# A change to a kernel

A Trainium2 kernel in Tile for eight cores. Each change is traced through the code before it is run; then its result is given, and at the end why.

## The inputs

From the reference program:

~~~python
kernel_name = 'mk_hybrid_d1_jaxref_r4_cc963f'
~~~

The reference program's inputs, by name, type and shape, before any split over the cores:

~~~text
L0_attn_a_x: bfloat16 [8, 512, 256]
L0_attn_a_w_qkv: bfloat16 [256, 768]
L0_attn_a_w_out: bfloat16 [256, 256]
L0_attn_a_pos_bias: bfloat16 [44, 16]
L0_attn_a_scale_embed: bfloat16 [44, 16]
L0_attn_a_if_gain: bfloat16 [16]
L0_attn_b_Wq: bfloat16 [256, 256]
L0_attn_b_bq: bfloat16 [256]
L0_attn_b_Wk: bfloat16 [256, 256]
L0_attn_b_bk: bfloat16 [256]
L0_attn_b_Wv: bfloat16 [256, 256]
L0_attn_b_bv: bfloat16 [256]
L0_attn_b_Wo: bfloat16 [256, 256]
L0_attn_b_bo: bfloat16 [256]
L0_ffn_enc_W: bfloat16 [256, 512]
L0_ffn_enc_b: bfloat16 [512]
L0_ffn_s2c_W: bfloat16 [512, 64]
L0_ffn_s2c_b: bfloat16 [64]
L0_ffn_rW1: bfloat16 [64, 64]
L0_ffn_rb1: bfloat16 [64]
L0_ffn_rW2: bfloat16 [64, 8]
L0_ffn_rb2: bfloat16 [8]
L0_ffn_We1: bfloat16 [8, 64, 256]
L0_ffn_be1: bfloat16 [8, 256]
L0_ffn_We2: bfloat16 [8, 256, 64]
L0_ffn_be2: bfloat16 [8, 64]
L0_ffn_c2s_W: bfloat16 [64, 512]
L0_ffn_c2s_b: bfloat16 [512]
L0_ffn_dec_W: bfloat16 [512, 256]
L0_ffn_dec_b: bfloat16 [256]
L0_ffn_ln_g: bfloat16 [256]
L0_ffn_ln_b: bfloat16 [256]
~~~

## The kernel

This version passes the check below. Lines that stand in the diff are not repeated here, as marked.

~~~python
import numpy as np
import ml_dtypes
import concourse.bass as bass
import concourse.tile as tile
from concourse import mybir
from concourse.kernels.custom_comms.mesh import tile_mesh_allgather_device
BF = mybir.dt.bfloat16
FH = mybir.dt.float16
F32 = mybir.dt.float32
ALU = mybir.AluOpType
ACTF = mybir.ActivationFunctionType
AX = mybir.AxisListType
NEG = -1e38
# ... lines 14 to 19 stand in the diff
    return bass.AP(ap.tensor, ap.offset, [list(ap.ap[0])] + [list(d) for d in dims])
def const_table():
    t = np.zeros((128, 1024), np.float32)
    p = np.arange(128)
    t[:, 0:128] = np.eye(128)
    t[:, 128:136] = (p[:, None] // 16) == np.arange(8)[None, :]
    t[:, 136:180] = np.where(p[:, None] < np.array(OFFS)[None, :], NEG, 0.0)
    t[:, 180:308] = np.where(np.arange(128)[None, :] > p[:, None], NEG, 0.0)
    t[:, 308:436] = np.where(np.arange(128)[None, :] < p[:, None], NEG, 0.0)
    for r in range(4):
        t[r, 436 + 128 * r:436 + 128 * r + 128] = 1.0
    return t[:, :948].astype(ml_dtypes.bfloat16)
def kernel(tc, ins, outs):
    nc = tc.nc
    out = outs[0]
    tab = const_table()
    ctab = nc.inline_tensor(np.ascontiguousarray(tab[:, :436]), name="ctab")
    btab = nc.inline_tensor(np.ascontiguousarray(tab[0:4, 436:]), name="btab")
    with (
# ... lines 39 to 50 stand in the diff
    def R(shape, tag, dt=BF, bufs=2):
# ... lines 52 to 59 stand in the diff
        pe.matmul(o, l, r, start=start, stop=stop, skip_group_check=True)
    def row(name, n, dst, eng=sp):
        d = ins[name]
        d = d[tuple(slice(None) for _ in d.shape)]
        eng.dma_start(out=dst, in_=bass.AP(d.tensor, d.offset, [[0, 1], [1, n]]))
    xb = W([128, 4, 256], "xb")
    xin = ins["L0_attn_a_x"][0, :, :].rearrange("(i p) c -> p i c", p=128)
    sp.dma_start(out=xb[:, 0, :], in_=xin[:, 0, :])
    cst = W([128, 436], "cst")
    act.dma_start(out=cst[:], in_=ctab[:, :])
    wqkv = W([128, 2, 768], "wqkv")
    sp.dma_start(out=wqkv[:], in_=ins["L0_attn_a_w_qkv"][:, :].rearrange("(k p) c -> p k c", p=128))
    ident = cst[:, 0:128]
    se = W([44, 16], "se")
    act.dma_start(out=se[:], in_=ins["L0_attn_a_scale_embed"][:, :])
    sp.dma_start(out=xb[:, 1:4, :], in_=xin[:, 1:4, :])
    pb = W([128, 704], "pb")
    pbd = ins["L0_attn_a_pos_bias"][:, :]
    act.dma_start(out=pb[:], in_=bass.AP(pbd.tensor, pbd.offset, [[0, 128], [1, 704]]))
    IB = W([17, 704], "IB")
    sp.dma_start(out=IB[16:17, :], in_=bass.AP(pbd.tensor, pbd.offset, [[0, 1], [1, 704]]))
    gainb = W([128, 16], "gainb")
    gd = ins["L0_attn_a_if_gain"][:]
    sp.dma_start(out=gainb[:], in_=bass.AP(gd.tensor, gd.offset, [[0, 128], [1, 16]]))
    wout = W([128, 2, 256], "wout")
    sp.dma_start(out=wout[:], in_=ins["L0_attn_a_w_out"][:, :].rearrange("(k p) c -> p k c", p=128))
# ... lines 86 to 93 stand in the diff
    We1 = W([65, 8, 256], "We1")
    rW1 = W([65, 64], "rW1")
    rW2 = W([65, 8], "rW2")
    We2 = W([128, 16, 64], "We2")
    c2sW = W([64, 512], "c2sW")
    decW = W([128, 4, 256], "decW")
    encb = W([4, 128], "encb")
    c2sb = W([4, 128], "c2sb")
    be2r = W([1, 512], "be2r")
    decb = W([1, 256], "decb")
    colb = W([64, 1], "colb")
    blk = W([4, 512], "blk")
# ... lines 106 to 137 stand in the diff
    dve.tensor_copy(identh[:], ident)
    ones = W([128, 128], "ones")
    blockones = blk[:]
    cmask = cst[:, 180:308]
    cmaskT = cst[:, 308:436]
    xnT = W([128, 2, 608], "xnT", FH)
    qT = W([128, 2, 512], "qT", FH)
    kTe = W([128, 2, 608], "kTe", FH)
    kTo = W([128, 2, 610], "kTo", FH)
    dve.memset(xnT[:, :, 0:96], 0.0)
    dve.memset(kTe[:, :, 0:96], 0.0)
    dve.memset(kTo[:, :, 0:98], 0.0)
    prod = [W([128, 41, PW], "prod%d" % c, FH) for c in range(2)]
    vaug = [W([128, 16, 17], "vaug%d" % i, FH) for i in range(4)]
    v96 = [W([128, 16, 17], "v96_%d" % i, FH) for i in range(4)]
    mT = W([17, 640], "mT")
    cont = [W([65, 128], "cont%d" % i, FH) for i in range(3)]
    rhid = [W([65, 128], "rhid%d" % i, FH) for i in range(2)]
# ... lines 156 to 299 stand in the diff
        mm(ps[:, 512:16 * J], ident, bmt[:, 512:16 * J], True, False)
        for jj in list(range(41)) + far_of[i]:
# ... lines 302 to 328 stand in the diff
            first = True
            for jj in js:
                for c in range(2):
                    mm(ps[:, jj * 16 + 8 * c:jj * 16 + 8 * c + 8], prod[c][:, jj, p0 + jj:p0 + jj + 128], Wj[:, jj, :], first, False)
# ... lines 333 to 347 stand in the diff
            mm(o[:, 17 * h:17 * h + 17], V(AT[i][:, h:h + 1], [16, 128]), vaug[i][:, h, :], False, i == 0)
# ... lines 349 to 459 stand in the diff
            for g in range(4):
                o = ps[:, 128 * g:128 * g + 128]
# ... lines 462 to 473 stand in the diff
        nmp = nmps[i % 2]
        pitch = L if i < 2 else 512
        ng = (4, 2, 1, 1)[i]
        units = [(tuple(range(g0, g0 + ng)), (r0, r0 + 1)) for g0 in range(0, 4, ng) for r0 in (0, 2)]
        def masked(bt, n, mask):
# ... lines 479 to 487 stand in the diff
                    c0 = pitch * (b * len(gs) + a)
                    mm(bt[:, c0:c0 + L], qTb[32 * r:32 * r + 32, g, t0:t0 + 128],
                       kTb[32 * r:32 * r + 32, g, 0:L], False, True)
            if ng > 1:
                src = V(bt[:], [512, 2], [pitch, ng], [1, L])
                dst = V(nmp[:, gs[0], rs[0], 16:17], [32, 2], [128, ng])
# ... lines 494 to 582 stand in the diff
        sp.dma_start(out=out[r, :, :].rearrange("(i p) c -> p i c", p=128), in_=every[:, r, :].rearrange("p (i c) -> p i c", i=4))
~~~

## The check

Each version is built for the chip and then run in the instruction-level simulator with its race detector on. The run must end, and the outputs must be finite and agree with the reference within bounds. A version can fail by a data race, a semaphore race, a deadlock, NaN or inf, wrong values, a read of memory that it has not written, or a refusal by the build. The simulator fills memory that was never written with NaN and refuses most reads of bytes that still belong to an earlier tile. Tile gives a tile its slot at its first write; tiles of one tag take their slots in the order in which the code first writes them, while other ready work may be reordered; a deadlock over slots is found when the kernel is built.

## Change 1, to the kernel above

~~~diff
--- before.py
+++ after.py
@@ -14,6 +14,61 @@
 OFFS = list(range(41)) + [128, 96, 384]
 EPS = 1e-5
 PW = 424
+class Sched:
+    def __init__(self, pools):
+        self.pools = {k: [0.0] * n for k, n in pools.items()}
+        self.eng = {}
+        self.ev = {}
+        self.tasks = []
+        self.end = 0.0
+        self.prio = 0
+    def spawn(self, gen, prio=None):
+        t = [gen, self.prio if prio is None else prio, self.end, None]
+        self.step(t)
+    def step(self, t):
+        try:
+            t[3] = next(t[0])
+            if t not in self.tasks:
+                self.tasks.append(t)
+        except StopIteration:
+            if t in self.tasks:
+                self.tasks.remove(t)
+    def done(self, *key):
+        self.ev[key] = self.end
+    def free(self, pool):
+        self.pools[pool].append(self.end)
+    def run(self):
+        while self.tasks:
+            moved = False
+            for t in list(self.tasks):
+                if isinstance(t[3], list):
+                    if all(k in self.ev for k in t[3]):
+                        t[2] = max([t[2]] + [self.ev[k] for k in t[3]])
+                        self.end, self.prio = t[2], t[1]
+                        self.step(t)
+                        moved = True
+            if moved:
+                continue
+            cands = []
+            for n, t in enumerate(self.tasks):
+                if isinstance(t[3], list):
+                    continue
+                e, want = t[3][0], (t[3][2] or "").split() if len(t[3]) > 2 else ()
+                if not all(self.pools[k] for k in want):
+                    continue
+                st = max([t[2], self.eng.get(e, 0.0)] + [min(self.pools[k]) for k in want])
+                cands.append((st, t[1], n, t))
+            assert cands, [(t[1], t[3]) for t in self.tasks]
+            m = min(c[0] for c in cands)
+            st, _, _, t = min((c for c in cands if c[0] <= m + 0.25), key=lambda c: (c[1], c[0], c[2]))
+            req = t[3]
+            for k in (req[2] or "").split() if len(req) > 2 else ():
+                self.pools[k].remove(min(self.pools[k]))
+            self.eng[req[0]] = st + req[1]
+            self.end = st + req[1] + (req[3] if len(req) > 3 else 0.15)
+            t[2] = self.end
+            self.prio = t[1]
+            self.step(t)
 def input_shard_spec():
     return {"L0_attn_a_x": (("core_a", "core_b", "hbm"), None, None)}
 def V(ap, *dims):
@@ -39,12 +94,12 @@
         tc.sbuf_pool(name="wp", bufs=1) as wp,
         tc.sbuf_pool(name="rot", bufs=2) as rp,
         tc.psum_pool(name="big", bufs=2) as bigp,
-        tc.psum_pool(name="acc", bufs=1) as accp,
-        tc.psum_pool(name="small", bufs=3) as smp,
+        tc.psum_pool(name="small", bufs=4) as smp,
         tc.tile_pool(name="dram", bufs=1, space=bass.MemoryType.DRAM) as dp,
     ):
-        body(tc, nc, ins, out, ctab, btab, wp, rp, bigp, accp, smp, dp)
-def body(tc, nc, ins, out, ctab, btab, wp, rp, bigp, accp, smp, dp):
+        with tc.manual_schedule():
+            body(tc, nc, ins, out, ctab, btab, wp, rp, bigp, smp, dp)
+def body(tc, nc, ins, out, ctab, btab, wp, rp, bigp, smp, dp):
     pe, dve, act, pool, sp = nc.tensor, nc.vector, nc.scalar, nc.gpsimd, nc.sync
     def W(shape, name, dt=BF, tag=None):
         return wp.tile(shape, dt, name=name, tag=tag or name)
@@ -52,8 +107,8 @@
         return rp.tile(shape, dt, name=tag, tag=tag, bufs=bufs)
     def big():
         return bigp.tile([128, 1024], F32, name="bigt", tag="bigt")
-    def acc():
-        return accp.tile([128, 512], F32, name="acct", tag="acct")
+    S = Sched({"big": 2, "sm": 4, "ffn": 2, "hx": 2, "xn": 3, "xt": 3, "oo": 2, "Pa": 1, "Pb": 2})
+    done, free, spawn = S.done, S.free, S.spawn
     def small(dt=F32):
         return smp.tile([128, 512 if dt == F32 else 1024], dt, name="smallt", tag="smallt")
     def mm(o, l, r, start, stop):
@@ -86,8 +141,11 @@
     AT = [W([128, 2688], "AT%d" % i, FH) for i in range(3)]
     AT = AT + [AT[0]]
     dsh = [dp.tile([128, 1168], FH, name="dsh%d" % i) for i in range(4)]
+    x2 = [W([128, 256], "x2_%d" % i, F32) for i in range(4)]
     Wn = {}
-    for n in "qkvo":
+    for n, k in (("q", 2), ("k", 3)):
+        Wn[n] = (x2[k][:].bitcast(BF).rearrange("p (k c) -> p k c", k=2), W([1, 256], "bb" + n))
+    for n in "vo":
         Wn[n] = (W([128, 2, 256], "Wb" + n), W([1, 256], "bb" + n))
     encW = W([128, 2, 512], "encW")
     s2cW = W([128, 4, 64], "s2cW")
@@ -106,32 +164,54 @@
     lng = W([128, 256], "lng")
     lnb = W([128, 256], "lnb")
     def late_loads():
+        yield "S", 0.6, None, 3.0
         sp.dma_start(out=encW[:], in_=ins["L0_ffn_enc_W"][:, :].rearrange("(k p) c -> p k c", p=128))
+        yield "S", 0.6, None, 3.0
         sp.dma_start(out=encb[:], in_=ins["L0_ffn_enc_b"][:].rearrange("(k p) -> k p", p=128))
+        yield "S", 0.6, None, 3.0
         sp.dma_start(out=blk[:], in_=btab[:, :])
+        yield "S", 0.6, None, 3.0
         sp.dma_start(out=s2cW[:], in_=ins["L0_ffn_s2c_W"][:, :].rearrange("(k p) c -> p k c", p=128))
         d = ins["L0_ffn_s2c_b"][:]
         with nc.allow_non_contiguous_dma(reason="tiny"):
+            yield "S", 0.6, None, 3.0
             sp.dma_start(out=colb[:], in_=bass.AP(d.tensor, d.offset, [[1, 64], [1, 1]]))
+        yield "S", 0.6, None, 3.0
         sp.dma_start(out=We1[0:64, :, :], in_=ins["L0_ffn_We1"][:, :, :].rearrange("e m h -> m e h"))
+        yield "S", 0.6, None, 3.0
         row("L0_ffn_be1", 2048, We1[64:65, :, :].rearrange("p e h -> p (e h)"))
+        yield "S", 0.6, None, 3.0
         sp.dma_start(out=rW1[0:64, :], in_=ins["L0_ffn_rW1"][:, :])
+        yield "S", 0.6, None, 3.0
         row("L0_ffn_rb1", 64, rW1[64:65, :])
+        yield "S", 0.6, None, 3.0
         sp.dma_start(out=rW2[0:64, :], in_=ins["L0_ffn_rW2"][:, :])
+        yield "S", 0.6, None, 3.0
         row("L0_ffn_rb2", 8, rW2[64:65, :])
+        yield "S", 0.6, None, 3.0
         sp.dma_start(out=We2[:], in_=ins["L0_ffn_We2"][:, :, :].rearrange("e (k p) m -> p (e k) m", p=128))
+        yield "S", 0.6, None, 3.0
         row("L0_ffn_be2", 512, be2r[:])
+        yield "S", 0.6, None, 3.0
         sp.dma_start(out=c2sW[:], in_=ins["L0_ffn_c2s_W"][:, :])
+        yield "S", 0.6, None, 3.0
         sp.dma_start(out=c2sb[:], in_=ins["L0_ffn_c2s_b"][:].rearrange("(k p) -> k p", p=128))
+        yield "S", 0.6, None, 3.0
         sp.dma_start(out=decW[:], in_=ins["L0_ffn_dec_W"][:, :].rearrange("(k p) c -> p k c", p=128))
+        yield "S", 0.6, None, 3.0
         row("L0_ffn_dec_b", 256, decb[:])
+        done("loads1")
         for nm, t in (("L0_ffn_ln_g", lng), ("L0_ffn_ln_b", lnb)):
             d = ins[nm][:]
+            yield "S", 0.6, None, 3.0
             sp.dma_start(out=t[:], in_=bass.AP(d.tensor, d.offset, [[0, 128], [1, 256]]))
         for n in "qkvo":
             t, b = Wn[n]
-            sp.dma_start(out=t[:], in_=ins["L0_attn_b_W" + n][:, :].rearrange("(k p) c -> p k c", p=128))
+            yield "S", 0.6, None, 3.0
+            sp.dma_start(out=t if n in "qk" else t[:], in_=ins["L0_attn_b_W" + n][:, :].rearrange("(k p) c -> p k c", p=128))
+            yield "S", 0.6, None, 3.0
             row("L0_attn_b_b" + n, 256, b[:])
+        done("loads")
     identh = W([128, 128], "identh", FH)
     mhalf = W([128, 1], "mhalf", F32)
     pool.memset(mhalf[:], -0.5)
@@ -156,144 +236,230 @@
     nmps = [W([128, 4, 4, 32], "nmp%d" % i) for i in range(2)]
     twos = W([1, 1], "twos")
     def memsets_a():
+        yield "V", 0.2
         dve.memset(mT[:], 1.0)
         dve.memset(mT[0:16, 512:640], NEG)
+        yield "G", 0.6
         for i in range(4):
             pool.memset(vaug[i][:, :, 16:17], 1.0)
             pool.memset(v96[i][:, :, 16:17], 1.0)
+        yield "G", 1.2
         pool.memset(AT[0][:].bitcast(F32), 0.0)
         for i in range(4):
+            yield "S", 0.6
             sp.dma_start(out=dsh[i][:], in_=AT[0][:, 0:1168])
-    def memsets_b():
         for i in range(1, 3):
+            yield "G", 1.2
             pool.memset(AT[i][:].bitcast(F32), 0.0)
+        done("AT")
+        yield "V", 0.2
         dve.memset(ones[:], 1.0)
         dve.memset(twos[:], 2.0)
+        yield "G", 0.5
         for t in cont + rhid:
             pool.memset(t[64:65, :], 1.0)
+        yield "G", 0.6
         for t in nmps:
             pool.memset(t[:].bitcast(F32), 0.0)
+        done("memsets")
     serep = W([44, 8, 16], "serep")
-    dve.tensor_copy(serep[:], V(se[:], [0, 8], [1, 16]))
-    ps = small(BF)
-    pe.transpose(ps[:, 0:44], serep[:].rearrange("p a b -> p (a b)"), ident[0:44, 0:44])
     seT = W([128, 44], "seT", F32)
-    dve.tensor_scalar(seT[:], ps[:, 0:44], 0.25, 0.25, ALU.mult, ALU.add)
     Wj = W([128, 44, 8], "Wj", FH)
-    bm = cst[:, 128:136]
-    dve.tensor_tensor(Wj[:], V(seT[:], [1, 44], [0, 8]), V(bm, [0, 44], [1, 8]), ALU.mult)
-    dve.tensor_copy(IB[0:16, :].rearrange("p (j h) -> p j h", h=16), V(ident[0:16, 0:16], [0, 44], [1, 16]))
     BM0 = W([128, 704], "BM0")
-    dve.tensor_tensor(BM0[:].rearrange("p (j h) -> p j h", h=16), pb[:].rearrange("p (j h) -> p j h", h=16),
-                      V(cst[:, 136:180], [1, 44], [0, 16]), ALU.add)
+    def weights_a():
+        yield "V", 0.2
+        dve.tensor_copy(serep[:], V(se[:], [0, 8], [1, 16]))
+        yield "P", 0.1, "sm"
+        ps = small(BF)
+        pe.transpose(ps[:, 0:44], serep[:].rearrange("p a b -> p (a b)"), ident[0:44, 0:44])
+        yield "V", 0.6
+        dve.tensor_scalar(seT[:], ps[:, 0:44], 0.25, 0.25, ALU.mult, ALU.add)
+        free("sm")
+        bm = cst[:, 128:136]
+        dve.tensor_tensor(Wj[:], V(seT[:], [1, 44], [0, 8]), V(bm, [0, 44], [1, 8]), ALU.mult)
+        yield "V", 1.2
+        dve.tensor_tensor(BM0[:].rearrange("p (j h) -> p j h", h=16), pb[:].rearrange("p (j h) -> p j h", h=16),
+                          V(cst[:, 136:180], [1, 44], [0, 16]), ALU.add)
+        dve.tensor_copy(IB[0:16, :].rearrange("p (j h) -> p j h", h=16), V(ident[0:16, 0:16], [0, 44], [1, 16]))
+        done("wa")
     cb = W([64, 1], "cb", F32)
     def prep_ffn():
+        yield [("loads1",), ("memsets",)]
+        yield "P", 0.2, "sm"
         ps = small()
         for k in range(4):
             mm(ps[0:64, 0:1], s2cW[:, k, :], ones[:, 0:1], k == 0, k == 3)
+        yield "V", 0.13
         dve.tensor_scalar(cb[:], ps[0:64, 0:1], 0.5, colb[:, 0:1], ALU.mult, ALU.add)
+        free("sm")
+        done("cb")
+        yield "P", 1.1, "sm"
         ps = small()
         for k in range(4):
             mm(ps[0:1, 0:256], ones[:, 0:1], decW[:, k, :], k == 0, False)
         mm(ps[0:1, 0:256], twos[0:1, 0:1], decb[:], False, True)
+        yield "V", 0.7
         dve.tensor_copy(drow_hi[:], ps[0:1, 0:256])
         dve.tensor_tensor(drow_lo[:], ps[0:1, 0:256], drow_hi[:], ALU.subtract)
+        free("sm")
+        done("drow")
     drow_hi = W([1, 256], "drow_hi")
     drow_lo = W([1, 256], "drow_lo")
     Wp = {n: W([128, 2, 16, 32], "Wp" + n) for n in "qk"}
     brow = {n: W([1, 16, 32], "br" + n) for n in "qk"}
     def prep_b():
+        yield [("loads",)]
         for n in "qk":
             t = Wp[n]
+            yield "G", 0.5
             pool.memset(t[:].bitcast(F32), 0.0)
-            src = Wn[n][0][:].rearrange("p k (h d) -> p k h d", d=16)
+            src = Wn[n][0].rearrange("p k (h d) -> p k h d", d=16)
             for k in range(2):
+                yield "G", 0.34
                 pool.tensor_copy(t[:, k, :, 0:16], src[:, k, :, :])
             r = brow[n]
+            yield "G", 0.6
             pool.memset(r[:], 0.0)
             pool.tensor_copy(r[:, :, 0:16], Wn[n][1][:].rearrange("p (h d) -> p h d", d=16))
             if n == "k":
                 pool.memset(r[:, :, 16:17], 1.0)
+        yield "G", 0.3
         for i in range(4):
             pool.memset(vb[i][:, :, 16:17], 1.0)
+        done("pb")
     x1 = [W([128, 256], "x1_%d" % i, F32) for i in range(4)]
-    x2 = [W([128, 256], "x2_%d" % i, F32) for i in range(4)]
-    x3 = [W([128, 256], "x3_%d" % i, F32, tag="x1_%d" % i) for i in range(4)]
-    fin = W([128, 4, 256], "fin")
-    def ln_stats(src, eps):
+    x3 = x1
+    fin = xb
+    def ln_mv(src):
         st = R([128, 6], "lnst", F32, 3)
         dve.bn_stats(st[:], src)
-        mv = R([128, 2], "lnmv", F32, 3)
+        mv = R([128, 2], "lnmv", F32, 5)
         dve.bn_aggr(mv[:], st[:])
+        return mv
+    def ln_rs(mv, eps):
         ve = R([128, 1], "lnve", F32, 3)
         pool.tensor_scalar(ve[:], mv[:, 1:2], eps, 1.0, ALU.add, ALU.mult)
-        rs = R([128, 1], "lnrs", F32, 3)
+        rs = R([128, 1], "lnrs", F32, 5)
         pool.tensor_tensor(rs[:], ve[:], mhalf[:], ALU.pow)
-        return mv, rs
-    def ln(src):
-        mv, rs = ln_stats(src, EPS)
+        return rs
+    def ln(src, box):
+        yield "V", 0.45
+        mv = ln_mv(src)
+        yield "G", 0.66
+        rs = ln_rs(mv, EPS)
+        yield "V", 0.32, "xn"
         xn = R([128, 256], "xn", FH, 3)
         dve.tensor_scalar(xn[:], src, mv[:, 0:1], rs[:], ALU.subtract, ALU.mult)
-        return xn
-    def transpose2(xn, dst):
+        box.append(xn)
+    def transpose2(xn, dst, tok, box=None):
+        yield "P", 0.25, "sm xt" if tok == "xn" and dst is None else "sm"
         ps = small(FH)
         for k in range(2):
             pe.transpose(ps[:, 128 * k:128 * k + 128], xn[:, 128 * k:128 * k + 128], identh[:])
+        if tok:
+            free(tok)
+        if dst is None:
+            dst = R([128, 2, 128], "fxT", FH, 3)
+            box.append(dst)
+            dst = dst[:]
+        yield "A", 0.27
         act.copy(dst, ps[:, 0:256].rearrange("p (k t) -> p k t", k=2))
+        free("sm")
     def a_qkv(i):
         t0 = 128 * i
-        xn = ln(xb[:, i, :])
-        transpose2(xn, xnT[:, :, 96 + t0:96 + t0 + 128])
+        box = []
+        yield from ln(xb[:, i, :], box)
+        yield from transpose2(box[0], xnT[:, :, 96 + t0:96 + t0 + 128], "xn")
         xs = lambda k, a=0: xnT[:, k, 96 + t0 - a:96 + t0 - a + 128]
+        done("xnT", i)
+        yield "P", 0.9, "sm"
         ps = small()
         for m in range(4):
             for k in range(2):
                 mm(ps[:, 128 * m:128 * m + 128], wqkv[:, k, 128 * m:128 * m + 128], xs(k), m == 0 and k == 0, k == 1)
         pv = ps[:].rearrange("p (m t) -> p m t", m=4)
+        yield "A", 0.8
         act.copy(qT[:, :, t0:t0 + 128], pv[:, 0:2, :])
         act.copy(kTe[:, :, 96 + t0:96 + t0 + 128], pv[:, 2:4, :])
         act.copy(kTo[:, :, 97 + t0:97 + t0 + 128], pv[:, 2:4, :])
+        free("sm")
+        done("qk", i)
+        if i > 0:
+            yield [("xnT", i - 1)]
+        yield "P", 0.9, "sm"
         ps = small()
         for k in range(2):
             mm(ps[:, 0:256], xs(k), wqkv[:, k, 512:768], k == 0, k == 1)
         for k in range(2):
             mm(ps[:, 256:512], xs(k, 96), wqkv[:, k, 512:768], False, k == 1)
+        yield "A", 0.53
         act.copy(vaug[i][:, :, 0:16], ps[:, 0:256].rearrange("p (h d) -> p h d", d=16))
         act.copy(v96[i][:, :, 0:16], ps[:, 256:512].rearrange("p (h d) -> p h d", d=16))
+        free("sm")
+        done("v", i)
     far_of = {0: [42], 1: [41, 42], 2: [41, 42], 3: [41, 42, 43]}
     farp = {}
-    def a_prods(i):
+    def a_prods(i, lo, hi, eng, e):
         t0 = 128 * i
         p0 = 128 * (i % 3)
+        yield [("qk", k) for k in range(i + 1)] + ([("sl", 0), ("wa",)] if i == 3 else [])
         for c in range(2):
             q = qT[:, c, t0:t0 + 128]
-            for lo, hi, eng in ((0, 33, dve), (33, 41, pool)):
-                for par in range(2):
-                    js = [j for j in range(lo, hi) if j % 2 == par]
-                    n, j0 = len(js), js[0]
-                    o = V(prod[c][:, j0, p0:p0 + 1], [2 * PW, n], [1, 128])
-                    if par == 0:
-                        kk = kTe[:, c, 96 + t0 - j0:96 + t0 - j0 + 1]
-                    else:
-                        kk = kTo[:, c, 97 + t0 - j0:97 + t0 - j0 + 1]
-                    eng.tensor_tensor(o, V(q, [0, n], [1, 128]), V(kk, [-2, n], [1, 128]), ALU.mult)
-                    if i == 3:
-                        o = V(prod[c][:, j0, 384:385], [2 * PW, n], [1, 40])
-                        eng.tensor_tensor(o, V(q, [0, n], [1, 40]), V(kk, [-2, n], [1, 40]), ALU.mult)
-        for jj in far_of[i]:
-            fp = R([128, 2, 128], "farp%d" % jj, FH, 2)
-            d = OFFS[jj]
-            if jj == 42:
-                kk = kTe[:, :, t0:t0 + 128]
-            else:
-                kk = kTe[:, :, 96 + t0 - d:96 + t0 - d + 128]
-            pool.tensor_tensor(fp[:], qT[:, :, t0:t0 + 128], kk, ALU.mult)
-            farp[(i, jj)] = fp
+            for par in range(2):
+                js = [j for j in range(lo, hi) if j % 2 == par]
+                n, j0 = len(js), js[0]
+                yield e, 1.12
+                o = V(prod[c][:, j0, p0:p0 + 1], [2 * PW, n], [1, 128])
+                if par == 0:
+                    kk = kTe[:, c, 96 + t0 - j0:96 + t0 - j0 + 1]
+                else:
+                    kk = kTo[:, c, 97 + t0 - j0:97 + t0 - j0 + 1]
+                eng.tensor_tensor(o, V(q, [0, n], [1, 128]), V(kk, [-2, n], [1, 128]), ALU.mult)
+                if i == 3:
+                    yield e, 0.42
+                    o = V(prod[c][:, j0, 384:385], [2 * PW, n], [1, 40])
+                    eng.tensor_tensor(o, V(q, [0, n], [1, 40]), V(kk, [-2, n], [1, 40]), ALU.mult)
+        done("prods", i, e)
+        if e == "G":
+            if i >= 2:
+                yield [("tl", i - 2)]
+            for jj in far_of[i]:
+                yield "G", 0.63
+                fp = R([128, 2, 128], "farp%d" % jj, FH, 1 if jj == 43 else 2)
+                d = OFFS[jj]
+                if jj == 42:
+                    kk = kTe[:, :, t0:t0 + 128]
+                else:
+                    kk = kTe[:, :, 96 + t0 - d:96 + t0 - d + 128]
+                pool.tensor_tensor(fp[:], qT[:, :, t0:t0 + 128], kk, ALU.mult)
+                farp[(i, jj)] = fp
+            done("farp", i)
     farw = {}
+    def a_far(i, ps, nm):
+        fj = far_of[i]
+        lo, n = fj[0], len(fj)
+        ft = R([128, 3, 16], "ft", F32, 2)
+        dve.tensor_tensor(ft[:, 0:n, :], V(ps[:, lo * 16:lo * 16 + 1], [16, n], [1, 16]), V(nm[:], [0, n], [1, 16]), ALU.add)
+        free("big")
+        yield "A", 0.13
+        fe = R([128, 3, 16], "fe", FH, 2)
+        act.activation(fe[:, 0:n, :], ft[:, 0:n, :], ACTF.Exp)
+        yield [("v", i)] + ([("aout", i - 2)] if i >= 2 else [])
+        ws = []
+        for a, jj in enumerate(fj):
+            yield "G", 0.6
+            w = R([128, 16, 17], "farw%d" % jj, FH, 1 if jj == 43 else 2)
+            vv = v96[i] if jj == 42 else vaug[i - 1] if jj == 41 else vaug[0]
+            pool.tensor_tensor(w[:], V(fe[:, a, :], [1, 16], [0, 17]), vv[:], ALU.mult)
+            ws.append(w)
+        farw[i] = ws
+        done("far", i)
     def a_tlayout(i):
         t0 = 128 * i
         p0 = 128 * (i % 3)
         J = 44 if i == 3 else 43
+        yield [("prods", i, "V"), ("prods", i, "G"), ("farp", i), ("wa",)]
+        yield "P", 3.2, "big"
         ps = big()
         bmt = BM0 if i == 0 else pb
         mm(ps[:, 0:512], ident, bmt[:, 0:512], True, False)
@@ -302,27 +468,23 @@
             for c in range(2):
                 l = prod[c][:, jj, p0:p0 + 128] if jj < 41 else farp[(i, jj)][:, c, :]
                 mm(ps[:, jj * 16 + 8 * c:jj * 16 + 8 * c + 8], l, Wj[:, jj, :], False, True)
+        done("tl", i)
+        yield "V", 0.92
         nm = R([128, 16], "negm", BF, 2)
         dve.tensor_reduce(nm[:], V(ps[:], [1, 16], [16, J]), AX.X, ALU.max, negate=True)
+        spawn(a_far(i, ps, nm))
+        yield "P", 0.1, "sm"
         pt = small(BF)
         pe.transpose(pt[0:16, 0:128], nm[:], ident)
+        yield "A", 0.16
         act.copy(mT[0:16, t0:t0 + 128], pt[0:16, 0:128])
-        fj = far_of[i]
-        lo, n = fj[0], len(fj)
-        ft = R([128, 3, 16], "ft", F32, 2)
-        dve.tensor_tensor(ft[:, 0:n, :], V(ps[:, lo * 16:lo * 16 + 1], [16, n], [1, 16]), V(nm[:], [0, n], [1, 16]), ALU.add)
-        fe = R([128, 3, 16], "fe", FH, 2)
-        act.activation(fe[:, 0:n, :], ft[:, 0:n, :], ACTF.Exp)
-        ws = []
-        for a, jj in enumerate(fj):
-            w = R([128, 16, 17], "farw%d" % jj, FH, 2)
-            vv = v96[i] if jj == 42 else vaug[i - 1] if jj == 41 else vaug[0]
-            pool.tensor_tensor(w[:], V(fe[:, a, :], [1, 16], [0, 17]), vv[:], ALU.mult)
-            ws.append(w)
-        farw[i] = ws
+        free("sm")
+        done("mT", i)
     def a_slayout(i):
         s0 = 128 * i
         p0 = 128 * (i % 3)
+        yield [("mT", i)] + ([("mT", i + 1)] if i < 3 else [])
+        yield "P", 4.2, "big"
         ps = big()
         for b in range(2):
             js = range(0, 32) if b == 0 else range(32, 41)
@@ -333,15 +495,26 @@
                     first = False
         for jj in range(41):
             mm(ps[:, jj * 16:jj * 16 + 16], mT[:, s0 + jj:s0 + jj + 128], IB[:, jj * 16:jj * 16 + 16], False, True)
-        P = R([128, 656], "Pa", FH, 2)
+        done("sl", i)
+        yield "A", 0.6, "Pa"
+        P = R([128, 656], "Pa", FH, 1)
         act.activation(P[:], ps[:, 0:656], ACTF.Exp)
+        free("big")
+        if i == 3:
+            yield [("aout", 1)]
+        yield [("AT",)]
+        yield "S", 2.5, None, 5.0
         d = dsh[i][:]
         sp.dma_start(out=bass.AP(d.tensor, d.offset, [[1168, 128], [1, 656]]), in_=P[:])
+        free("Pa")
         for q in range(4):
             sp.dma_start(out=AT[i][32 * q:32 * q + 32, 512 * q:512 * q + 1152],
                          in_=bass.AP(d.tensor, d.offset + 32 * q * 1168, [[1152, 32], [1, 1152]]))
+        done("AT", i)
     def a_out(i):
-        o = acc()
+        yield [("AT", i), ("far", i), ("v", i)] + ([("AT", i - 1)] if i else [])
+        yield "P", 1.8, "sm"
+        o = small()
         for a, w in enumerate(farw[i]):
             mm(o[:, 0:272], ident, w[:].rearrange("p h d -> p (h d)"), a == 0, False)
         for h in range(16):
@@ -349,111 +522,186 @@
         if i > 0:
             for h in range(16):
                 mm(o[0:40, 17 * h:17 * h + 17], V(AT[i - 1][:, 2048 + h:2049 + h], [16, 40]), vaug[i - 1][:, h, :], False, True)
+        done("aout", i)
+        yield "V", 0.17
         ov = o[:, 0:272].rearrange("p (h d) -> p h d", d=17)
         rl = R([128, 16], "rl", F32, 2)
         dve.reciprocal(rl[:], ov[:, :, 16])
+        yield "G", 0.17
         pool.tensor_tensor(rl[:], rl[:], gainb[:], ALU.mult)
+        yield "V", 0.34, "oo"
         on = R([128, 256], "on", FH, 2)
         dve.tensor_tensor(on[:].rearrange("p (h d) -> p h d", d=16), ov[:, :, 0:16], V(rl[:], [1, 16], [0, 16]), ALU.mult)
+        free("sm")
         oT = R([128, 2, 128], "oT", FH, 2)
-        transpose2(on, oT[:])
+        yield from transpose2(on, oT[:], None)
+        yield "P", 0.5, "sm"
         ps = small()
         for k in range(2):
             mm(ps[:, 0:256], oT[:, k, :], wout[:, k, :], k == 0, k == 1)
+        free("oo")
+        yield "V", 0.34
         dve.tensor_tensor(x1[i][:], ps[:, 0:256], xb[:, i, :], ALU.add)
+        free("sm")
+        done("x1", i)
     nf = [0]
-    def ffn(xin, xout):
-        xn = ln(xin)
-        xt = R([128, 2, 128], "fxT", FH, 2)
-        transpose2(xn, xt[:])
+    def f_router(ct, rh, key, box):
+        yield "P", 0.15, "sm"
+        ps = small()
+        mm(ps[0:64, 0:128], rW1[:], ct[:], True, True)
+        yield "A", 0.16
+        act.activation(rh[0:64, :], ps[0:64, 0:128], ACTF.Tanh)
+        free("sm")
+        yield "P", 0.1, "sm"
+        ps = small()
+        mm(ps[:, 0:8], rh[:], rW2[:], True, True)
+        yield "V", 0.2
+        lg = R([128, 8], "lg", F32, 3)
+        dve.tensor_copy(lg[:], ps[:, 0:8])
+        free("sm")
+        m8 = R([128, 8], "m8", F32, 3)
+        dve.max(m8[:], lg[:])
+        yield "G", 0.15
+        nm = R([128, 1], "rnm", F32, 3)
+        pool.tensor_scalar(nm[:], m8[:, 0:1], -1.0, 0.0, ALU.mult, ALU.add)
+        yield "A", 0.2
+        ex = R([128, 8], "rex", F32, 3)
+        act.activation(ex[:], lg[:], ACTF.Exp, bias=nm[:])
+        yield "V", 0.45
+        gm = R([128, 8], "gm", F32, 3)
+        gs = R([128, 1], "gs", F32, 3)
+        dve.scalar_tensor_tensor(gm[:], lg[:], m8[:, 1:2], ex[:], ALU.is_ge, ALU.mult, accum_out=gs[:])
+        gr = R([128, 1], "gr", F32, 3)
+        dve.reciprocal(gr[:], gs[:])
+        gates = R([128, 8], "gates", F32, 3)
+        dve.tensor_scalar(gates[:], gm[:], gr[:], None, ALU.mult)
+        box.append(gates)
+        done("gates", key)
+    def f_relu(bt, h, key, b):
+        hf = h[:].rearrange("p a t -> p (a t)")
+        if b % 2 == 0:
+            yield "A", 0.48
+            act.activation(hf, bt[:], ACTF.Relu)
+        else:
+            yield "V", 0.6
+            dve.tensor_scalar(hf, bt[:], 0.0, None, ALU.max)
+        free("sm")
+        done("relu", key, b)
+    def f_xpb(xin, xpb, key):
+        yield "G", 0.63
+        pool.tensor_tensor(xpb[:], xin, lnb[:], ALU.add)
+        done("xpb", key)
+    def ffn(xin, xout, wait, key):
+        yield [wait, ("loads1",), ("cb",), ("drow",)]
+        yield "V", 0.45, "ffn"
+        mv = ln_mv(xin)
+        yield "G", 0.66
+        rs = ln_rs(mv, EPS)
+        yield "V", 0.32, "xn"
+        xn = R([128, 256], "xn", FH, 3)
+        dve.tensor_scalar(xn[:], xin, mv[:, 0:1], rs[:], ALU.subtract, ALU.mult)
+        tb = []
+        yield from transpose2(xn, None, "xn", tb)
+        xt = tb[0]
+        yield "P", 1.3, "sm"
         ps = small()
         mm(ps[:], encb[:], blockones, True, False)
         for m in range(4):
             for k in range(2):
                 mm(ps[:, 128 * m:128 * m + 128], encW[:, k, 128 * m:128 * m + 128], xt[:, k, :], False, k == 1)
+        free("xt")
+        yield "A", 0.48
         th = R([128, 4, 128], "th", FH, 2)
         act.activation(th[:].rearrange("p m t -> p (m t)"), ps[:], ACTF.Tanh, scale=0.5)
+        free("sm")
+        yield "P", 0.45, "sm"
         ps = small()
         for k in range(4):
             mm(ps[0:64, 0:128], s2cW[:, k, :], th[:, k, :], k == 0, k == 3)
+        yield "V", 0.26
         ct = cont[nf[0] % 3]
         rh = rhid[nf[0] % 2]
         nf[0] += 1
         dve.tensor_scalar(ct[0:64, :], ps[0:64, 0:128], 0.5, cb[:], ALU.mult, ALU.add)
-        ps = small()
-        mm(ps[0:64, 0:128], rW1[:], ct[:], True, True)
-        act.activation(rh[0:64, :], ps[0:64, 0:128], ACTF.Tanh)
+        free("sm")
+        box = []
+        spawn(f_router(ct, rh, key, box))
         hs = []
+        yield "P", 0.0, "hx"
         for b in range(4):
+            yield "P", 0.45, "sm"
             bt = small()
             for a in range(4):
                 e, mt = 2 * b + a // 2, a % 2
                 mm(bt[:, 128 * a:128 * a + 128], We1[:, e, 128 * mt:128 * mt + 128], ct[:], a == 0, a == 3)
-            h = R([128, 4, 128], "hexp", FH, 6)
-            hf = h[:].rearrange("p a t -> p (a t)")
-            if b % 2 == 0:
-                act.activation(hf, bt[:], ACTF.Relu)
-            else:
-                dve.tensor_scalar(hf, bt[:], 0.0, None, ALU.max)
+            h = R([128, 4, 128], "hexp", FH, 8)
             hs.append(h)
-        ps = small()
-        mm(ps[:, 0:8], rh[:], rW2[:], True, True)
-        lg = R([128, 8], "lg", F32, 2)
-        dve.tensor_copy(lg[:], ps[:, 0:8])
-        m8 = R([128, 8], "m8", F32, 2)
-        dve.max(m8[:], lg[:])
-        nm = R([128, 1], "rnm", F32, 2)
-        pool.tensor_scalar(nm[:], m8[:, 0:1], -1.0, 0.0, ALU.mult, ALU.add)
-        ex = R([128, 8], "rex", F32, 2)
-        act.activation(ex[:], lg[:], ACTF.Exp, bias=nm[:])
-        gm = R([128, 8], "gm", F32, 2)
-        gs = R([128, 1], "gs", F32, 2)
-        dve.scalar_tensor_tensor(gm[:], lg[:], m8[:, 1:2], ex[:], ALU.is_ge, ALU.mult, accum_out=gs[:])
-        gr = R([128, 1], "gr", F32, 2)
-        dve.reciprocal(gr[:], gs[:])
-        gates = R([128, 8], "gates", F32, 2)
-        dve.tensor_scalar(gates[:], gm[:], gr[:], None, ALU.mult)
+            spawn(f_relu(bt, h, key, b))
+        yield [("relu", key, b) for b in range(4)] + [("gates", key)]
+        yield "P", 1.3, "sm"
         eo = small()
         mm(eo[:], ones[0:1, 0:128], be2r[:], True, False)
         for e in range(8):
             for mt in range(2):
                 mm(eo[:, 64 * e:64 * e + 64], hs[e // 2][:, 2 * (e % 2) + mt, :], We2[:, 2 * e + mt, :], False, mt == 1)
+        free("hx")
+        yield "V", 0.6
         ge = R([128, 8, 64], "ge", FH, 2)
-        dve.tensor_tensor(ge[:], eo[:].rearrange("p (e m) -> p e m", e=8), V(gates[:], [1, 8], [0, 64]), ALU.mult)
+        dve.tensor_tensor(ge[:], eo[:].rearrange("p (e m) -> p e m", e=8), V(box[0][:], [1, 8], [0, 64]), ALU.mult)
+        free("sm")
+        yield "P", 0.85, "sm"
         ps = small()
         for e in range(8):
             mm(ps[0:64, 0:128], ge[:, e, :], ident, e == 0, e == 7)
-        of = R([64, 128], "of", FH, 2)
+        yield "A", 0.16
+        of = R([64, 128], "of", FH, 3)
         act.copy(of[:], ps[0:64, 0:128])
+        free("sm")
+        yield "P", 0.85, "sm"
         ps = small()
         mm(ps[:], c2sb[:], blockones, True, False)
         for m in range(4):
             mm(ps[:, 128 * m:128 * m + 128], c2sW[:, 128 * m:128 * m + 128], of[:], False, True)
+        yield "A", 0.48
         th2 = R([128, 4, 128], "th2", FH, 2)
         act.activation(th2[:].rearrange("p m t -> p (m t)"), ps[:], ACTF.Tanh, scale=0.5)
+        free("sm")
+        xpb = R([128, 256], "xpb", F32, 2)
+        spawn(f_xpb(xin, xpb, key))
+        yield "P", 1.2, "sm"
         ps = small()
         mm(ps[:, 0:256], ones[0:1, 0:128], drow_hi[:], True, False)
         mm(ps[:, 0:256], ones[0:1, 0:128], drow_lo[:], False, False)
         for k in range(4):
             mm(ps[:, 0:256], th2[:, k, :], decW[:, k, :], False, k == 3)
+        yield "A", 0.27
         dt_ = R([128, 256], "dth", F32, 2)
         act.activation(dt_[:], ps[:, 0:256], ACTF.Tanh, scale=0.25)
-        mv, rs = ln_stats(dt_[:], 4 * EPS)
-        xpb = R([128, 256], "xpb", F32, 2)
-        pool.tensor_tensor(xpb[:], xin, lnb[:], ALU.add)
+        free("sm")
+        yield "V", 0.85
+        mv = ln_mv(dt_[:])
         u = R([128, 256], "lnu", F32, 2)
         dve.scalar_tensor_tensor(u[:], dt_[:], mv[:, 0:1], lng[:], ALU.subtract, ALU.mult)
+        yield "G", 0.66
+        rs = ln_rs(mv, 4 * EPS)
+        yield [("xpb", key)]
+        yield "V", 0.4
         dve.scalar_tensor_tensor(xout, u[:], rs[:], xpb[:], ALU.mult, ALU.add)
+        free("ffn")
+        done(*key)
     qTb = W([128, 4, 512], "qTb", FH)
     kTb = W([128, 4, 512], "kTb", FH)
-    qaug = W([128, 4, 512], "qaug", FH)
     vb = [W([128, 16, 17], "vb%d" % i, FH) for i in range(4)]
     def b_qkv(i):
         t0 = 128 * i
-        xn = ln(x2[i][:])
-        xt = R([128, 2, 128], "fxT", FH, 2)
-        transpose2(xn, xt[:])
-        for n, dst, sc in (("q", qTb, 0.25), ("k", kTb, 1.0)):
+        yield [("x2", i), ("pb",), ("memsets",)]
+        box = []
+        yield from ln(x2[i][:], box)
+        tb = []
+        yield from transpose2(box[0], None, "xn", tb)
+        xt = tb[0]
+        for n, dst, sc in (("k", kTb, 1.0), ("q", qTb, 0.25)):
+            yield "P", 1.3, "sm"
             ps = small()
             wf = Wp[n][:].rearrange("p k h d -> p k (h d)")
             bf = brow[n][:].rearrange("p h d -> p (h d)")
@@ -462,12 +710,39 @@
                 mm(o, bf[:, 128 * g:128 * g + 128], ones[0:1, 0:128], g == 0, False)
                 for k in range(2):
                     mm(o, wf[:, k, 128 * g:128 * g + 128], xt[:, k, :], False, k == 1)
+            yield "A", 0.48
             act.activation(dst[:, :, t0:t0 + 128], ps[:].rearrange("p (g t) -> p g t", g=4), ACTF.Copy, scale=sc)
+            free("sm")
+        done("bqk", i)
+        yield "P", 0.6, "sm"
         ps = small()
         mm(ps[:, 0:256], ones[0:1, 0:128], Wn["v"][1][:], True, False)
         for k in range(2):
             mm(ps[:, 0:256], xt[:, k, :], Wn["v"][0][:, k, :], False, k == 1)
+        free("xt")
+        yield "A", 0.27
         act.copy(vb[i][:, :, 0:16], ps[:, 0:256].rearrange("p (h d) -> p h d", d=16))
+        free("sm")
+        done("bv", i)
+    def b_max(i, bt, src, dst, n, L, u):
+        yield "V", 0.07 + n * L * 1.04e-3
+        dve.tensor_reduce(dst, src, AX.X, ALU.max, negate=True)
+        free("big")
+        done("bmax", i, u)
+    def b_exp(i, bt, pitch, heads, L, u, o, started):
+        n = len(heads)
+        yield "A", 0.05 + n * L / 1200.0, "Pb"
+        Pt = R([128, 1024], "Pb", FH, 2)
+        P = Pt[:, 0:n * L].rearrange("p (a l) -> p a l", a=n)
+        act.activation(P, V(bt[:], [pitch, n], [1, L]), ACTF.Exp)
+        free("big")
+        yield "P", 0.04 * n * (i + 1)
+        for a, h in enumerate(heads):
+            for j in range(i + 1):
+                mm(o[:, 17 * h:17 * h + 17], P[:, a, 128 * j:128 * j + 128], vb[j][:, h, :], not started, j == i)
+                started.append(1)
+        free("Pb")
+        done("bav", i, u)
     def b_attn(i):
         t0 = 128 * i
         L = t0 + 128
@@ -479,9 +754,12 @@
             per = 512 // pitch
             for b in range(0, n, per):
                 mm(V(bt[:, b * pitch + t0:b * pitch + t0 + 1], [pitch, per], [1, 128]), ident, V(mask, [0, per], [1, 128]), True, False)
-        for gs, rs in units:
+        yield [("bqk", k) for k in range(i + 1)] + ([("qaug", i - 2)] if i >= 2 else [])
+        n = 2 * ng
+        cost = n * 0.107 + n * L / 1200.0 / 2
+        for u, (gs, rs) in enumerate(units):
+            yield "P", cost, "big"
             bt = big()
-            n = len(gs) * len(rs)
             masked(bt, n, cmask)
             for a, g in enumerate(gs):
                 for b, r in enumerate(rs):
@@ -494,89 +772,76 @@
             else:
                 src = V(bt[:], [pitch, n], [1, L])
                 dst = V(nmp[:, gs[0], rs[0], 16:17], [32, n])
-            dve.tensor_reduce(dst, src, AX.X, ALU.max, negate=True)
+            spawn(b_max(i, bt, src, dst, n, L, u))
+        yield [("bmax", i, u) for u in range(len(units))]
+        yield "P", 0.45, "sm"
         ps = small()
         for g in range(4):
             mm(ps[:, 128 * g:128 * g + 128], nmp[:, g, :, :].rearrange("p r d -> p (r d)"), ident, g == 0, True)
-        dve.tensor_tensor(qaug[:, :, t0:t0 + 128], ps[:].rearrange("p (g t) -> p g t", g=4), qTb[:, :, t0:t0 + 128], ALU.add)
-        o = acc()
-        ofirst = True
-        for gs, rs in units:
+        yield "V", 0.6
+        qaug = R([128, 4, 128], "qaug", FH, 2)
+        dve.tensor_tensor(qaug[:], ps[:].rearrange("p (g t) -> p g t", g=4), qTb[:, :, t0:t0 + 128], ALU.add)
+        free("sm")
+        done("qaug", i)
+        yield [("bv", k) for k in range(i + 1)]
+        o = None
+        started = []
+        for u, (gs, rs) in enumerate(units):
+            if o is None:
+                yield "P", 0.0, "sm"
+                o = small()
+            yield "P", cost, "big"
             bt = big()
-            n = len(gs) * len(rs)
             masked(bt, n, cmaskT)
             for a, g in enumerate(gs):
                 for j in range(i + 1):
                     for b, r in enumerate(rs):
                         c0 = pitch * (b * len(gs) + a) + 128 * j
                         mm(bt[:, c0:c0 + 128], kTb[32 * r:32 * r + 32, g, 128 * j:128 * j + 128],
-                           qaug[32 * r:32 * r + 32, g, t0:t0 + 128], False, True)
-            Pt = R([128, 1024], "Pb", FH, 3)
-            P = Pt[:, 0:n * L].rearrange("p (a l) -> p a l", a=n)
-            act.activation(P, V(bt[:], [pitch, n], [1, L]), ACTF.Exp)
-            for a, g in enumerate(gs):
-                for b, r in enumerate(rs):
-                    h = 4 * g + r
-                    for j in range(i + 1):
-                        mm(o[:, 17 * h:17 * h + 17], P[:, b * len(gs) + a, 128 * j:128 * j + 128], vb[j][:, h, :], ofirst, j == i)
-                        ofirst = False
+                           qaug[32 * r:32 * r + 32, g, :], False, True)
+            heads = [4 * g + r for r in rs for g in gs]
+            spawn(b_exp(i, bt, pitch, heads, L, u, o, started))
+        yield [("bav", i, u) for u in range(len(units))]
+        yield "V", 0.17
         ov = o[:, 0:272].rearrange("p (h d) -> p h d", d=17)
         rl = R([128, 16], "rl", F32, 2)
         dve.reciprocal(rl[:], ov[:, :, 16])
+        yield "V", 0.34, "oo"
         on = R([128, 256], "on", FH, 2)
         dve.tensor_tensor(on[:].rearrange("p (h d) -> p h d", d=16), ov[:, :, 0:16], V(rl[:], [1, 16], [0, 16]), ALU.mult)
+        free("sm")
         oT = R([128, 2, 128], "oT", FH, 2)
-        transpose2(on, oT[:])
+        yield from transpose2(on, oT[:], None)
+        yield "P", 0.6, "sm"
         ps = small()
         mm(ps[:, 0:256], ones[0:1, 0:128], Wn["o"][1][:], True, False)
         for k in range(2):
             mm(ps[:, 0:256], oT[:, k, :], Wn["o"][0][:, k, :], False, k == 1)
+        free("oo")
+        yield "V", 0.34
         dve.tensor_tensor(x3[i][:], ps[:, 0:256], x2[i][:], ALU.add)
-    def f1(i):
-        ffn(x1[i][:], x2[i][:])
-    def f2(i):
-        ffn(x3[i][:], fin[:, i, :])
-    a_qkv(0)
-    memsets_a()
-    late_loads()
-    a_qkv(1)
-    a_prods(0)
-    a_tlayout(0)
-    memsets_b()
-    a_qkv(2)
-    a_prods(1)
-    a_tlayout(1)
-    a_slayout(0)
-    a_out(0)
-    a_qkv(3)
-    prep_ffn()
-    prep_b()
-    a_prods(2)
-    a_tlayout(2)
-    a_slayout(1)
-    a_out(1)
-    f1(0)
-    a_prods(3)
-    a_tlayout(3)
-    a_slayout(2)
-    a_out(2)
-    f1(1)
-    b_qkv(0)
-    a_slayout(3)
-    a_out(3)
-    b_attn(0)
-    f1(2)
-    b_qkv(1)
-    f2(0)
-    b_attn(1)
-    f1(3)
-    b_qkv(2)
-    f2(1)
-    b_attn(2)
-    b_qkv(3)
-    f2(2)
-    b_attn(3)
-    f2(3)
+        free("sm")
+        done("x3", i)
+    S.end = 3.0
+    for i in range(4):
+        spawn(a_qkv(i), i)
+    spawn(weights_a(), 4)
+    for i in range(4):
+        spawn(a_prods(i, 0, 33, dve, "V"), 5 + i)
+        spawn(a_prods(i, 33, 41, pool, "G"), 5 + i)
+        spawn(a_tlayout(i), i)
+        spawn(a_slayout(i), i)
+        spawn(a_out(i), i)
+    spawn(memsets_a(), 9)
+    spawn(late_loads(), 20)
+    spawn(prep_ffn(), 21)
+    spawn(prep_b(), 22)
+    for i in range(4):
+        spawn(ffn(x1[i][:], x2[i][:], ("x1", i), ("x2", i)), 10 + i)
+        spawn(b_qkv(i), 30 + i)
+        spawn(b_attn(i), 40 + i)
+        spawn(ffn(x3[i][:], fin[:, i, :], ("x3", i), ("fin", i)), 50 + i)
+    S.run()
     every = W([128, 8, 1024], "every", tag="prod0")
     tile_mesh_allgather_device(tc, every[:], fin[:].rearrange("p i c -> p (i c)"), "R p f -> S p R f", replica_groups=[list(range(8))])
     for r in range(8):
~~~

### Trace

**Step 1, hunks in order.**
- `Sched`: a Python list scheduler with engines, pool counts and events. It only fixes the order in which instructions are emitted.
- Pools: `acc` goes and `small` becomes 4 buffers. The body runs under `tc.manual_schedule()`.
- `x2` moves up. Wq and Wk are loaded into `x2[2]` and `x2[3]` through a BF bitcast.
- `late_loads`, `memsets_a`, `weights_a`, `prep_ffn` and `prep_b` become generators.
- `x3 = x1`, `fin = xb`. `lnmv`, `lnrs`, `hexp`, `fxT`, `Pa`, `Pb`, `qaug`, `of` and the router tags change counts.
- Attention A, FFN and attention B become generators gated by events. The fixed call list is replaced by spawns and `S.run()`.

**Step 2, PSUM.** A big tile is 128x1024 F32, 4 KiB, two banks; two of them make 4 banks. Four small tiles make 4 more. The total is 8, which is exactly the PSUM. `a_out` and `b_attn` now take `o = small()`, one bank each.

**Step 3, are pool counts honest?** Each `free` must follow the last emitted access.
- `a_tlayout`: `spawn(a_far(i, ps, nm))` runs up to its first yield at once, so the `ft` add reads `ps` before `free("big")`.
- `f_relu` and `b_max` emit their read, then free.
- `a_out` frees `sm` after the `on` multiply, the last reader of `ov`.
- `Pa` has one buffer and is freed after the DMA that reads `P`.
- In `b_attn`, `o` takes its Tile slot at its first matmul, after the count was taken. The count still caps live tiles at 4.

No count exceeds its slots.

**Step 4, can the counts deadlock?** Holders of `o` in `b_attn` wait for `big` and `Pb`, whose holders need no `sm`. Waiters for `oo` hold `sm`, and `oo` holders need `sm`; four `b_attn` tasks with two already past `oo` leave at most two such holds. `sl(3)` holds `Pa` while waiting for `("aout", 1)`, which needs `sl(1)` to have passed `Pa`. `sl(1)` needs mT 1 and 2, and mT 3 comes after `prods 3`, which waits for `sl 0`; `sl(1)` also has lower priority number. The order holds.

**Step 5, aliased weights.** Does `f1(2)` overwrite `x2[2]` before `prep_b` copies Wq? No event links them: `ffn` waits for x1, `loads1`, `cb` and `drow`, not `pb`. The order rests on simulated time.
- Each load costs 0.6 + 3.0 = 3.6. `loads1` is at T after 17 loads; ten more put `loads` at T + 36.
- `prep_ffn` sets `drow` near T + 2.7. The `ffn` pool admits two.
- A sum of one FFN chain gives about 18, and with contention `f1(0)` ends near T + 21.8. `f1(2)` then starts, so its final `scalar_tensor_tensor(xout, ...)` is near T + 39.5 at the earliest.
- `prep_b` copies q near T + 36.65 and T + 37.1, and k near T + 39.0 and T + 39.5. `f1(3)` writes `x2[3]` past T + 47.

An xpb add on G may delay the copies by 0.6, which leaves over 1.5. Later x1 only moves the writes later. Tile then sees the read before the write and orders the hazard.

**Step 6, `memsets_a` at priority 9.** `dve.memset(mT[:], 1.0)` must be emitted before any copy into `mT[0:16, ...]`, and no event enforces it. If starved by DVE products (priority 5 to 8) it would erase mT. Run from 3.0:
- V: four `ln_mv` from 3.0 to 5.18, mixed with xn(0) at 4.41; xn(1) 5.18; xn(2) 5.73; the first `weights_a` op at 6.05; xn(3) at 6.39 to 6.71.
- At 6.71 nothing of lower number stands within 0.25 for long: `prods(0)` waits for `qk 0`, near 7.70, and `weights_a` is waiting on PE until 7.1. The memset is granted at 6.71.
- Its next request, the `vaug` ones on G, is at 7.06, before products at 7.70 (more than 0.25 away).

The first `mT` copy needs products, then a 3.2 tlayout, so it is after 15. `vaug` ones precede `a_far`. The AT memsets may wait long behind G products, but `a_slayout` has `yield [("AT",)]`.

**Step 7, other memset readers.** `ones` and `twos` are read after `("memsets",)` through `prep_ffn`; `cont` and `rhid` through `cb`; `nmps` through `b_qkv`; `vb` ones and `brow` through `("pb",)`. Every one is gated.

**Step 8, product columns.** `prods(3)` reuses columns 0 to 127 of tile 0 and waits for `("sl", 0)`, itself after `tl 0`. `sl(2)` reads up to column 423; 384 to 423 come from `prods(3)`, gated by `("mT", 3)`. `sl(3)` reads stale finite columns 128 to 167, with `mT` at NEG from 512.

**Step 9, AT reuse.** `AT[3]` is `AT[0]`. `a_out(1)` reads `AT[0]` and `sl(3)` waits for `aout 1` before its DMA. `dsh` zeroing precedes the event `AT`.

**Step 10, previous-tile reads.** `xs(k, 96)` waits for `("xnT", i-1)`. `a_prods` waits for all `qk` up to i. `a_far` reads `vaug[i-1]` but of the v events waits only for `("v", i)`; `a_qkv(i-1)` has the lower number and equal chain, so its v copy precedes the far weights of tile i, which follow a whole tlayout.

**Step 11, rotating tags.** `farp` waits for `tl i-2`; `farw` for `aout i-2`; `hexp` 8 matches `hx` 2; `xn` and `fxT` match 3. `lnmv` 5 covers four `a_qkv`. `qaug` has 2, and `b_attn(2)` waits for `("qaug", 0)`, created but not yet fully read. `b_attn(0)` has two units and the lower number, and `bqk 2` follows `f1(2)` and a b_qkv, so its reads are emitted first, by timing.

**Step 12, aliases and order of heads.** `x3[i]` overwrites `x1[i]` after `x2[i]` is complete, which read x1. `fin` slice i overwrites xb after `x1[i]` was formed. `heads = [4 * g + r for r in rs for g in gs]` gives index b·len(gs)+a, equal to the `c0` layout. `started` makes only the first emitted matmul into `o` use start, so, by the Trainium skill's PSUM rule, its clearing of the bank's written-bits happens once.

**Step 13, forecast.** No firm fault is found. The riskiest access is the FFN write of `x2[2]` over Wq, closed only by simulated time (ten loads at 3.6 each against the length of the FFN chain) and the two-deep `ffn` pool; the mT memset and `qaug` also rest on simulated time. If one slipped, wrong values or a slot deadlock would follow. A pass is expected.

Verdict before the run: it passes the check (chance of passing: 80 in 100).

### Result

The version passed the check.

## Why change 1 passed

A near version deadlocked:

~~~text
concourse.bass_interp.DeadlockException: Deadlock detected!
Tile farw42_969 (needed by I-970, InstTensorTensor from kernel.py::445) is waiting for a slot of tag 'farw42' (without tag= or offset=, a tile's tag is its name) of pool 'rot' (bufs=2); all of that tag's slots are held by farw42_575, farw42_720.
If the tiles on a line above must be live at the same time, raise bufs= for their tag or give some of them another tag.
Core 0, ins I-972, InstTensorTensor from kernel.py::415 deadlocked waiting for instruction I-970, InstTensorTensor from kernel.py::445 to start in instruction I-972
[cut]
~~~

From that version to this one (the hunks that bear on the fault; 18 others are left out):

~~~diff
--- before.py
+++ after.py
@@ -437,5 +445,5 @@
         fe = R([128, 3, 16], "fe", FH, 2)
         act.activation(fe[:, 0:n, :], ft[:, 0:n, :], ACTF.Exp)
-        yield [("v", i)]
+        yield [("v", i)] + ([("aout", i - 2)] if i >= 2 else [])
         ws = []
         for a, jj in enumerate(fj):
~~~

The place that broke in the near version was slot reuse in the rotating pool. `a_far` makes one `farw42` tile per tile i, the tag has two slots, and the reader is `a_out(i)`.

In the near version tiles 0 and 1 hold both slots (`farw42_575`, `farw42_720`). The third, `farw42_969`, belongs to i = 2 and is written by Pool instruction I-970. The only event wait before that multiply was `yield [("v", i)]`, so it could be emitted ahead of the matmuls in `a_out(0)` that free the first slot. I-972, another InstTensorTensor, cannot start until I-970 starts; likely it stands behind I-970 in Pool's queue. The message is cut there. Likely those matmuls in turn waited, through queue order, on work behind I-970.

This version waits with `yield [("v", i)] + ([("aout", i - 2)] if i >= 2 else [])`. `done("aout", i)` stands after all matmuls reading `farw[i]`, so every reader of tile i-2 is emitted before the new writer. The same rule is kept for `farp` by the event `tl`, and for `Pa`, `Pb`, `xn`, `xt` and `oo` by counted pools; no failing run of those is shown.

The rule comes from the message and the code: under a manual emission order, a slot's last reader must be emitted before its next writer where that reader waits, by data or through queue order, on that writer or on work behind it.

On a chip. No chip run of this version is shown, and a pass in the simulator leaves that open.

The trace in hindsight. Step 11 decided it: "`farw` for `aout i-2`" is the line that the near version lacked.

Step 4's bound of two such holds is true, but its reason leaves out `a_out`, which also takes `oo`. `b_attn(i)` waits for `("bqk", i)`, which follows `("x2", i)` and so `("x1", i)`, the last event of `a_out(i)`. So `a_out(i)` and `b_attn(i)` are never live together: at most four tasks compete, and two past `oo` leave two.

Step 5 is false in "T + 39.5 at the earliest". That value includes estimated contention; the yields summed without contention start that write near T + 38.9, still after the q copies, but with the `xpb` delay the margin is a little over 1, not "over 1.5". Its "past T + 47" for `x2[3]` also rests on contention: without any, `f1(3)` would start its write near T + 38.9 too, before the k copies near T + 39.0 and T + 39.5. It also left out the 2.5 `S` requests of `a_slayout`, which can delay the loads. The pass settles the Wq overlay, the `mT` memset and the `qaug` order for this schedule only; Steps 5, 6, 10 and 11 rest on simulated time.

To carry over. When a kernel fixes its own emission order, check for each rotating tag that the last reader of the slot being reused is emitted before its next writer where that reader waits on that writer or on work behind it, for example through an event or a counted pool that admits no more live tiles of the tag than it has slots.
